# A change to a kernel

A Trainium2 kernel in raw Bass. Each change is traced through the code before it is run; then its result is given, and at the end why.

## The inputs

From the reference program:

~~~python
kernel_name = 'mk_prb_d2_jaxref_r8_0c3c84'
~~~

The reference program's inputs, by name, type and shape:

~~~text
L0_attn_x: float32 [8, 512, 128]
L0_attn_Q: float32 [64, 128, 16]
L0_attn_K: float32 [64, 128, 16]
L0_attn_V: float32 [64, 128, 16]
L0_attn_W: float32 [128, 64, 16]
L0_ffn_router_weight: float32 [32, 128]
L0_ffn_e_score_bias: float32 [32]
L0_ffn_gate_up_proj: float32 [32, 128, 128]
L0_ffn_down_proj: float32 [32, 128, 64]
L0_ffn_shared_gate_w: float32 [128, 128]
L0_ffn_shared_up_w: float32 [128, 128]
L0_ffn_shared_down_w: float32 [128, 128]
L1_attn_norm_w: float32 [128]
L1_attn_Wq: float32 [128, 128]
L1_attn_Wk: float32 [128, 64]
L1_attn_Wv: float32 [128, 64]
L1_attn_Wo: float32 [128, 128]
L1_attn_gate: float32 []
L1_attn_log_temperature: float32 []
L1_ffn_qweights: int32 [6, 128, 128]
L1_ffn_scales: float32 [6, 128, 8]
L1_ffn_biases: float32 [6, 128]
L1_ffn_lora_a: float32 [6, 32, 128]
L1_ffn_lora_b: float32 [6, 128, 32]
L1_ffn_ln_gamma: float32 [3, 128]
L1_ffn_ln_beta: float32 [3, 128]
~~~

## The kernel

This version passes the check below. Parts that the changes do not touch are left out, as marked.

~~~python
from contextlib import ExitStack
import concourse.bass as bass
from concourse import mybir
F32 = mybir.dt.float32
F32R = mybir.dt.float32r
BF16 = mybir.dt.bfloat16
I32 = mybir.dt.int32
U32 = mybir.dt.uint32
ACT = mybir.ActivationFunctionType
ALU = mybir.AluOpType
AX = mybir.AxisListType.X
P = 128
B, T, D = 8, 512, 128
TILES = T // P
H0, DQ = 16, 64
PAIRS = H0 // 2
E, I, TOPK = 32, 64, 6
UNITS = 1 + E // 2
H1, KV1, HD1 = 4, 2, 32
QKV1 = (H1 + 2 * KV1) * HD1
R, GROUP, NLIN = 32, 16, 6
BLOCKS = NLIN // 2
EPS = 1e-5
EPS_RMS = 1e-6
EPS_L2 = 1e-12
NORM_MIN = 1e-12
NEG = -1e30
GONE = -3e38
TAKEN = 3e38
SCALE0 = (DQ / D) / DQ
OUT0 = 1.0 / H0
G = 4
ROUNDS0 = B * PAIRS
TT = B * TILES
LNS = 1 + BLOCKS
STEPS = BLOCKS * G
CHUNKS = [[3], [2, 0], [1]]
NCH = len(CHUNKS)
SCORE_BANK = [0, 2, 0]
SCORE_COL = {3: 0, 2: 0, 0: 384, 1: 0}
# ... lines 41 to 48 stand in the diff
def split_matmul(nc, out, lhs, rhs, start, stop, **kw):
    (lh, ll), (rh, rl) = lhs, rhs
    nc.tensor.matmul(out, lh, rh, start=start, stop=False, **kw)
    nc.tensor.matmul(out, lh, rl, start=False, stop=False, **kw)
    return nc.tensor.matmul(out, ll, rh, start=False, stop=stop, **kw)
class Chain:
    def __init__(self, eng, sem, base):
        self.eng, self.sem, self.base, self.n = eng, sem, base, 0
    def step(self, ins):
        ins.then_inc(self.sem, 1)
        self.n += 1
        self.eng.wait_ge(self.sem, self.base + self.n)
        return self
def build(nc, a, out_dram):
    with ExitStack() as ctx:
        def sb(name, shape, dt=F32):
            return ctx.enter_context(nc.sbuf_tensor(name, shape, dt))
        def sem(name):
            return ctx.enter_context(nc.semaphore(name))
        x_all = sb("x_all", [P, B, TILES, D])
# ... lines 69 to 78 left out
        rw_raw = sb("rw_raw", [P, E])
        rw_hi = sb("rw_hi", [P, E], F32R)
        rw_lo = sb("rw_lo", [P, E], F32R)
        ebias = sb("ebias", [P, E])
# ... lines 83 to 105 left out
        xt_hi = sb("xt_hi", [P, 2, T], F32R)
        xt_lo = sb("xt_lo", [P, 2, T], F32R)
# ... lines 108 to 114 left out
        rrow = sb("rrow", [P, RROWS, T])
        pt = sb("pt", [P, 2, TILES, TILES, P])
        yt = sb("yt", [P, PAIRS, T])
        rl, rexp, comb = (sb(n, [P, TILES, E]) for n in ("rl", "rexp", "comb"))
# ... lines 119 to 121 left out
        corr, left = (sb(n, [P, TILES, E + 2]) for n in ("corr", "left"))
        route_sum = sb("route_sum", [P, 2, TILES])
        crow = sb("crow", [P, CROWS, T])
# ... lines 125 to 144 left out
        qw = probs[:, 0:NLIN * D].rearrange("p (n d) -> p n d", n=NLIN).bitcast(I32)
        qs, bias_raw = (probs[:, k * NLIN * D:(k + 1) * NLIN * D].rearrange("p (n d) -> p n d", n=NLIN) for k in (1, 2))
        la, lb = (flat_pt[0:R, k * NLIN * D:(k + 1) * NLIN * D].rearrange("p (n d) -> p n d", n=NLIN) for k in (0, 1))
        lora = flat_pt[:, 2 * NLIN * D:3 * NLIN * D]
        room = [v_all[:, :, :].rearrange("p t n -> p (t n)"), room0[:, :], room1[:, :], flat_yt]
        def rows(v):
            return v.rearrange("p (t n) -> p t n", t=TILES)
        xn1 = [rows(room[g][:, 0:T]) for g in range(G)]
        ht = [room[g][:, T:2 * T] for g in range(G)]
        gt = [room[g][:, 2 * T:3 * T] for g in range(G)]
        zn = [rows(room[g][:, 3 * T:4 * T]) for g in range(G)]
        qkv1 = [rows(room[g][:, 4 * T:6 * T]) for g in range(G)]
        kn1 = [rows(room[g][:, 6 * T:7 * T]) for g in range(G)]
        y1t = [room[g][:, 7 * T:8 * T] for g in range(G)]
        QK = (H1 + KV1) * HD1
        sq1 = [rows(room[g][:, 6 * T:6 * T + TILES * QK]) for g in range(G)]
        psum = ctx.enter_context(nc.psum_tensor("psum", [P, 8, 512], F32))
        bank = [psum[:, i, :] for i in range(8)]
        TURN_BANK = [4, 5, 4, 5, 4]
        SUMS = bank[5]
        ACC = bank[7]
# ... lines 166 to 171 stand in the diff
            return ROUNDS0 + n - n // G
        x_loaded = [sem(f"x_loaded{i}") for i in range(B)]
# ... lines 174 to 180 stand in the diff
        ident_ready = sem("ident_ready")
        mask_ready = sem("mask_ready")
        pool_setup = sem("pool_setup")
        wqkv_hi_ready = sem("wqkv_hi_ready")
        wqkv_lo_ready = sem("wqkv_lo_ready")
        rw_hi_ready = sem("rw_hi_ready")
        rw_lo_ready = sem("rw_lo_ready")
        gu_hi_ready = sem("gu_hi_ready")
        gu_lo_ready = sem("gu_lo_ready")
        act_setup = sem("act_setup")
        lora_done = sem("lora_done")
        lora_taken = sem("lora_taken")
        lin_ready = sem("lin_ready")
        dve_chain = sem("dve_chain")
        var_ready = sem("var_ready")
        rstd_ready = sem("rstd_ready")
        row_ready = sem("row_ready")
        tr_done = sem("tr_done")
        xt_hi_ready = sem("xt_hi_ready")
# ... lines 200 to 202 left out
        rl_ready = sem("rl_ready")
# ... lines 204 to 208 left out
        crow_loaded = [sem(f"crow_loaded{i}") for i in range(CROWS)]
# ... lines 210 to 227 left out
        rrow0_loaded = [sem(f"rrow0_loaded{i}") for i in range(RROWS)]
# ... lines 229 to 239 left out
        rows_ready = sem("rows_ready")
# ... lines 241 to 253 left out
        gt_ready = sem("gt_ready")
        f_done = sem("f_done")
        h_ready = sem("h_ready")
        ffn_done = sem("ffn_done")
        ffn_ready = sem("ffn_ready")
        stored = sem("stored")
        sums = nc.dram_tensor("sums", (B, PAIRS, 2, TILES * P), F32).ap()
        weights = nc.dram_tensor("weights", (B, E, TILES * P), F32).ap()
        def max_count(n, c):
            return n * NCH + ([1, 2, 3] if n < ROUNDS0 and n % PAIRS == 0 else [1, 3, 2])[c]
        exp_count = max_count
        def turn_count(n, s):
            return n * TURNS + [1, 2, 5, 4, 3][s]
        def turned_rows(n):
            return pt1 if n >= ROUNDS0 and n % 2 else pt
        block = ctx.enter_context(nc.Block())
        x_v = a["x"].rearrange("b (t p) d -> b p t d", p=P)
# ... lines 271 to 277 stand in the diff
        late_loads = [
            (down[:, :, :], a["down"]), (w_out0[:, :, :], a["w_out0"]),
            (wqkv1[:, :], a["wqkv1"]), (norm_w[:, :], a["norm_w"]), (wo1[:, :], a["wo1"]),
            (gate1[:, :], a["gate1"].partition_broadcast(P)), (temp1[:, 0:1], a["temp1"].partition_broadcast(P)),
# ... lines 282 to 288 stand in the diff
        def _(sp):
            def load_x(b):
                sp.dma_start(x_all[:, b, :, :], x_v[b, :, :, :]).then_inc(x_loaded[b], 16)
            wqkv_v = a["wqkv"].rearrange("p (a b n) -> p a b n", a=3, n=P)
            load_x(0)
            for i, (ab, pairs) in enumerate(WQKV_PIECES):
                sp.dma_start(wqkv_raw[:, ab, pairs, :], wqkv_v[:, ab, pairs, :]).then_inc(wqkv_loaded[i], 16)
                if i == 0:
                    sp.dma_start(rw_raw[:, :], a["router"]).then_inc(router_loaded, 16)
                    sp.dma_start(ebias[:, :], a["ebias"].partition_broadcast(P)).then_inc(router_loaded, 16)
            sp.dma_start(gu_raw[:, :, :], a["gu"]).then_inc(gu_loaded, 16)
            for dst, src in late_loads:
                sp.dma_start(dst, src).then_inc(w_loaded, 16)
            for b in range(1, B):
                load_x(b)
            def store_weights(b):
                sp.wait_ge(combt_ready, b + 1)
                sp.dma_start(weights[b, :, :].rearrange("e (t q) -> (e t) q", q=P), combt).then_inc(combt_stored, 16)
                sp.wait_ge(combt_stored, 16 * (b + 1))
            def spread_weights(b, u):
                m = b * (UNITS - 1) + u - 1
                if m >= CROWS:
                    sp.wait_ge(hm_ready, m - CROWS + 1)
                for h in range(2):
                    sp.dma_start(crow[h * I:(h + 1) * I, m % CROWS, :],
                                 weights[b, 2 * (u - 1) + h, :].partition_broadcast(I)).then_inc(crow_loaded[m % CROWS], 16)
            def store_sums(b):
                sp.wait_ge(rinv0_copied, b + 1)
                sp.dma_start(sums[b, :, :, :].rearrange("p h (t q) -> (p h t) q", q=P), rinv0_rows).then_inc(rinv0_stored, 16)
            def spread_sums0(b, p):
                n = b * PAIRS + p
                if n >= RROWS:
                    sp.wait_ge(y_divided, n - RROWS + 1)
                for h in range(2):
                    sp.dma_start(rrow[h * DQ:(h + 1) * DQ, p % RROWS, :], sums[b, p, h, :].partition_broadcast(DQ)).then_inc(rrow0_loaded[p % RROWS], 16)
            for b in range(B):
                store_weights(b)
                for u in range(1, 1 + CROWS):
                    spread_weights(b, u)
# ... lines 328 to 342 stand in the diff
                sp.wait_ge(rows_ready, b + 1)
                sp.dma_start(out_v[b, :, :, :], x_all[:, b, :, :]).then_inc(stored, 16)
            sp.wait_ge(stored, 16 * B)
        @block.gpsimd
        def _(pool):
            setup = Chain(pool, pool_setup, 0)
            pool.memset(mhalf[:, :], -0.5).then_inc(pool_setup, 1)
            setup.n += 1
            setup.step(pool.memset(ident[:, :], 0.0))
            pool.affine_select(out=ident[:, :], in_=ident[:, :], compare_op=ALU.not_equal, fill=1.0, base=0,
                               pattern=[[-1, P]], channel_multiplier=1).then_inc(ident_ready, 1)
            def inv_sqrt0(b):
                s = slice(b * TILES, (b + 1) * TILES)
                pool.wait_ge(var_ready, b + 1)
                pool.tensor_tensor(rstd[:, s], var[:, s], mhalf[:, s], ALU.pow).then_inc(rstd_ready, 1)
            def causal_pieces(later, hide, k):
                for h in range(P // k):
# ... lines 360 to 368 left out
            pool.memset(corr[:, :, E:E + 2], GONE).then_inc(mask_ready, 1)
# ... lines 370 to 376 left out
            def divide_batch(b):
                for p in range(PAIRS):
                    n = b * PAIRS + p
                    pool.wait_ge(rrow0_loaded[n % RROWS], 32 * (n // RROWS + 1))
                    pool.wait_ge(y_ready, n + 1)
                    pool.tensor_tensor(yt[:, p, :], yt[:, p, :], rrow[:, p % RROWS, :], ALU.mult).then_inc(y_divided, 1)
# ... lines 383 to 388 left out
            def second_layer_weights():
# ... lines 390 to 395 left out
                pool.wait_ge(w1_loaded, W1_LOADS)
                for part in range(3):
                    rest = slice(32 * part, 32 * part + 32) if part else slice(0, P)
                    for k in range(part):
                        if k:
                            setup.step(pool.tensor_copy(bias_bf[rest, :, :], bias_raw[rest, :, :]))
                        setup.step(pool.tensor_tensor(bias_raw[rest, :, :], bias_raw[rest, :, :], bias_bf[rest, :, :], ALU.subtract))
                    setup.step(pool.tensor_copy(bias_bf[rest, :, :], bias_raw[rest, :, :]))
                setup.step(pool.tensor_copy(lin[:, :, :], qw))
# ... lines 405 to 409 left out
            def inv_sqrt1(b):
                s = slice(b * TILES, (b + 1) * TILES)
                pool.wait_ge(x1_var_ready, b + 1)
                setup.step(pool.tensor_tensor(rstd[:, s], var[:, s], mhalf[:, s], ALU.pow))
                pool.tensor_tensor(nmr[:, s], nmean[:, s], rstd[:, s], ALU.mult)
                setup.step(pool.tensor_tensor(rsmall[:, 1, s], rstd[:, s], rstd[:, s], ALU.mult))
                setup.step(pool.tensor_tensor(rsmall[:, 1, s], rsmall[:, 1, s], mv[:, s, 1], ALU.mult))
                setup.step(pool.tensor_scalar(rsmall[:, 1, s], rsmall[:, 1, s], EPS_RMS, None, ALU.add))
                pool.tensor_tensor(rsmall[:, 0, s], rsmall[:, 1, s], mhalf[:, s], ALU.pow).then_inc(x1_rstd_ready, 1)
            for b in range(B):
                if b < B - 1:
# ... lines 421 to 424 left out
                else:
                    inv_sqrt1(b - 1)
            for q in range(GROUPS):
# ... lines 428 to 458 left out
                inv_sqrt(0, 3)
                add_rows1(2)
                inv_sqrt(1, 0)
                norm_qk(0)
                inv_sqrt(1, 1)
                add_rows1(0)
                inv_sqrt(1, 2)
                inv_sqrt(1, 3)
                inv_norms(1, 0)
                add_rows1(3)
                inv_sqrt(2, 0)
                inv_sqrt(2, 1)
                inv_norms(1, 1)
                inv_sqrt(2, 2)
                inv_sqrt(2, 3)
                norm_qk(1)
                for g in range(2, G):
# ... lines 476 to 485 stand in the diff
                        pool.tensor_tensor(y1t[g], y1t[g], rrow[:, 0, :], ALU.mult).then_inc(y_divided, 1)
        @block.scalar
        def _(act):
            def load_table(func):
# ... lines 490 to 503 stand in the diff
                act.activation(gu_hi[:, u, :], gu_raw[:, u, :], ACT.Copy).then_inc(gu_hi_ready, 1)
            def second_layer_weights():
                act.wait_ge(w_loaded, W_LOADS)
                act.activation(wqkv1[:, :], wqkv1[:, :], ACT.Copy, scale=norm_w[:, 0:1])
                act.activation(wo1[:, :], wo1[:, :], ACT.Copy, scale=gate1[:, 0:1]).then_inc(act_setup, 1)
                act.wait_ge(lora_done, 1)
                act.activation(lora[:, 0:512], bank[4], ACT.Copy).then_inc(lora_taken, 1)
                act.activation(lora[:, 512:NLIN * D], bank[5][:, 0:NLIN * D - 512], ACT.Copy).then_inc(lora_taken, 1)
            def router_exps(b):
                act.wait_ge(rl_ready, b + 1)
                act.activation(rexp[:, :, :], rl[:, :, :], ACT.Exp).then_inc(rexp_done, 1)
            def copy_xt(b):
                act.wait_ge(tr_done, b + 1)
                act.activation(xt_hi[:, b % 2, :], bank[4], ACT.Copy).then_inc(xt_hi_ready, 1)
            def exps(rnd, c):
                act.wait_ge(max_ready, max_count(rnd, c))
                for t in CHUNKS[c]:
# ... lines 521 to 525 left out
            def take_values(b, fills):
                for f in fills:
                    t, half = f // VHALVES, f % VHALVES
                    act.wait_ge(v_done, b * FILLS + f + 1)
                    act.activation(v_all[:, t, half * 512:(half + 1) * 512], bank[4 + f % 2], ACT.Copy).then_inc(v_taken, 1)
            def round_q(n, scale):
                act.wait_ge(qk_done, n * 2 + 1)
                act.activation(qk_hi[:, n % 2, 0, :], qk_banks(n)[0], ACT.Copy, scale=scale).then_inc(qk_hi_ready, 1)
            def round_k(n):
                act.wait_ge(qk_done, n * 2 + 2)
                act.activation(qk_hi[:, n % 2, 1, :], qk_banks(n)[1], ACT.Copy).then_inc(qk_hi_ready, 1)
            def take_tile1(rnd):
                act.wait_ge(turned, turn_count(rnd, 4))
                act.activation(turned_rows(rnd)[:, :, 0:2, 1, :], bank[TURN_BANK[4]].rearrange("p (h j q) -> p h j q", h=2, q=P), ACT.Copy).then_inc(pt4_ready, 1)
            def take_sums1(n):
                act.wait_ge(sums_turned, n + 1)
                act.wait_ge(y_divided, ROUNDS0 + n)
                act.activation(rrow[:, 0, :], SUMS, ACT.Copy).then_inc(rrow_ready, 1)
            def take_sums0(b):
                act.wait_ge(rinv0_turned, b + 1)
                act.activation(rinv0_rows, SUMS[0:PAIRS * 2 * TILES, 0:P], ACT.Copy).then_inc(rinv0_copied, 1)
            def copy_y(n):
                act.wait_ge(y_done, n + 1)
                act.activation(yt[:, n % PAIRS, :], bank[6], ACT.Copy).then_inc(y_ready, 1)
# ... lines 550 to 554 left out
            def copy_combt(b):
                act.wait_ge(combt_done, b + 1)
                act.activation(combt, bank[7][:, 0:P], ACT.Copy).then_inc(combt_ready, 1)
            def first_layer(b):
# ... lines 559 to 562 left out
                for p in range(PAIRS):
# ... lines 564 to 566 left out
                    if p < PAIRS - 1:
                        round_q(n + 1, SCALE0)
# ... lines 569 to 583 left out
                    if b == 0 and p == len(GU_PIECES):
                        act.wait_ge(w_loaded, W_LOADS)
                        act.activation(w_out0[:, :, :], w_out0[:, :, :], ACT.Copy, scale=OUT0).then_inc(act_setup, 1)
                take_tile1(b * PAIRS + PAIRS - 1)
                for u in range(UNITS):
                    silu(b * UNITS + u, u)
                    if b == B - 1 and u == ROWS_AFTER:
                        act.wait_ge(y_done, ROUNDS0)
                        norm_rows1(0, 0)
                    if u == 1:
                        copy_y(b * PAIRS + PAIRS - 1)
                        take_sums0(b)
                    if b < B - 1:
                        if u == ROWS_AFTER:
                            copy_xt(b + 1)
                        if u == QK_AFTER:
                            round_q((b + 1) * PAIRS, SCALE0)
                            round_k((b + 1) * PAIRS)
                        if b == 0 and u == LORA_AFTER:
                            second_layer_weights()
                        if V_AFTER <= u < V_AFTER + FILLS // 2:
                            take_values(b + 1, range(2 * (u - V_AFTER), 2 * (u - V_AFTER) + 2))
            def norm_rows1(n0, g):
                act.wait_ge(x1_rstd_ready, n0 + g + 1)
                for t in range(TILES):
                    k = (n0 + g) * TILES + t
                    last = act.activation(xn1[g][:, t, :], x_all[:, n0 + g, t, :], ACT.Identity, scale=rstd[:, k:k + 1], bias=nmr[:, k:k + 1])
# ... lines 611 to 616 stand in the diff
            act.wait_ge(gu_done, B * UNITS)
            norm_rows1(0, 1)
            norm_rows1(0, 2)
            load_table(ACT.Gelu)
            def take_ht(q, g):
                act.wait_ge(tr1_done[g], q + 1)
                act.activation(ht[g], bank[g], ACT.Copy).then_inc(ht_ready[g], 1)
            take_ht(0, 0)
            take_ht(0, 1)
            for q in range(GROUPS):
                n0 = q * G
                def take_qkv1(g):
                    act.wait_ge(qkv1_done, n0 + g + 1)
                    act.wait_ge(x1_rstd_ready, n0 + g + 1)
                    o = psum[:, 6:8, :].rearrange("p b n -> p (b n)")
                    for t in range(TILES):
                        k = (n0 + g) * TILES + t
                        last = act.activation(qkv1[g][:, t, :], o[:, t * QKV1:(t + 1) * QKV1], ACT.Copy, scale=rsmall[:, 0, k:k + 1])
# ... lines 635 to 677 left out
                def copy_y1(g):
                    act.wait_ge(y_done, ROUNDS0 + n0 + g + 1)
                    act.activation(y1t[g], bank[6], ACT.Copy).then_inc(y_ready, 1)
                for r in range(2 * G + 1):
# ... lines 682 to 694 left out
                    if r == 2 * G:
                        load_table(ACT.Gelu)
                        if q + 1 < GROUPS:
# ... lines 698 to 704 left out
                if q + 1 < GROUPS:
                    take_ht(q + 1, 1)
        @block.vector
        def _(dve):
# ... lines 709 to 719 left out
                dve.tensor_scalar(var[:, s], mv[:, s, 1], EPS, None, ALU.add).then_inc(var_ready, 1)
            def norm_rows(b, dst):
                dve.wait_ge(rstd_ready, b + 1)
                for t in range(TILES):
                    last = dve.tensor_scalar(dst[:, t, :], x_all[:, b, t, :], mv_b[:, b, t, 0:1], rstd_b[:, b, t:t + 1],
                                             ALU.subtract, ALU.mult)
                last.then_inc(row_ready, 1)
            def split_xt(b):
                dve.wait_ge(xt_hi_ready, b + 1)
                dve.tensor_tensor(xt_lo[:, b % 2, :], bank[4], xt_hi[:, b % 2, :].bitcast(F32), ALU.subtract).then_inc(xt_lo_ready, 1)
            def split_wqkv(i):
                ab, pairs = WQKV_PIECES[i]
                dve.wait_ge(wqkv_hi_ready, i + 1)
                dve.tensor_tensor(wqkv_lo[:, ab, pairs, :], wqkv_raw[:, ab, pairs, :], wqkv_hi[:, ab, pairs, :].bitcast(F32),
                                  ALU.subtract).then_inc(wqkv_lo_ready, 1)
            def over_experts(v):
                return v.unsqueeze(2).to_broadcast([P, TILES, E])
# ... lines 737 to 743 stand in the diff
                    dve.wait_ge(rinv0_stored, 16 * b)
                dve.tensor_tensor(rl[:, :, :], lg, over_experts(sm), ALU.add).then_inc(rl_ready, 1)
            def route_probabilities(b):
                dve.wait_ge(rexp_done, b + 1)
                chain.step(dve.tensor_reduce(sm, rexp[:, :, :], AX, ALU.add))
                chain.step(dve.reciprocal(ri, sm))
                chain.step(dve.tensor_tensor(rl[:, :, :], rexp[:, :, :], over_experts(ri), ALU.mult))
                chain.step(dve.tensor_tensor(chosen, rl[:, :, :], ebias[:, :].unsqueeze(1).to_broadcast([P, TILES, E]), ALU.add))
            def route_top():
                for t in range(TILES):
                    last = dve.max(top8[:, t, :], corr[:, t, 0:E])
                chain.step(last)
                chain.step(dve.memset(top8[:, :, TOPK:8], GONE))
            def route_mark():
                dve.wait_ge(mask_ready, 1)
                for t in range(TILES):
                    last = dve.match_replace(left[:, t, :], top8[:, t, :], corr[:, t, :], TAKEN)
                chain.step(last)
            def route_weights(b):
                if b:
                    dve.wait_ge(combt_stored, 16 * b)
                chain.step(dve.tensor_tensor(comb[:, :, :], left[:, :, 0:E], chosen, ALU.not_equal))
# ... lines 766 to 771 left out
            def route(b, p):
# ... lines 773 to 782 left out
                if p == 6 and b < B - 1:
                    stats0(b + 1)
                if p == 7 and b < B - 1:
                    variances0(b + 1)
            def rest_q(n, scale):
                dve.wait_ge(qk_hi_ready, n * 2 + 1)
                dve.scalar_tensor_tensor(qk_lo[:, n % 2, 0, :], qk_banks(n)[0], scale, qk_hi[:, n % 2, 0, :].bitcast(F32),
                                         ALU.mult, ALU.subtract).then_inc(qk_lo_ready, 1)
            def rest_k(n):
                dve.wait_ge(qk_hi_ready, n * 2 + 2)
                dve.tensor_tensor(qk_lo[:, n % 2, 1, :], qk_banks(n)[1], qk_hi[:, n % 2, 1, :].bitcast(F32), ALU.subtract).then_inc(qk_lo_ready, 1)
# ... lines 794 to 800 left out
                for t in CHUNKS[c]:
                    b, o = SCORE_BANK[c], SCORE_COL[t]
                    last = dve.tensor_reduce(mneg_h[:, :, t], psum[:, b:b + 2, o:o + P * (t + 1)], AX, ALU.max, negate=True)
                last.then_inc(max_ready, 1)
            def invert_sums(rnd):
                p = rnd % PAIRS
                dst = rinv0[:, p * 2 * TILES:(p + 1) * 2 * TILES]
                if rnd >= ROUNDS0:
                    dst = rinv1[:, rnd % 2 * 2 * TILES:(rnd % 2 + 1) * 2 * TILES]
                    if rnd % 2 == 0 and rnd > ROUNDS0:
                        dve.wait_ge(spread_ready, (rnd - ROUNDS0) // 2)
                dve.wait_ge(exp_done, rnd * NCH + NCH)
                dve.reciprocal(dst, rsum[:, rnd % 2, :]).then_inc(rinv_ready, 1)
            stats0(0)
            variances0(0)
            split_wqkv(0)
            norm_rows(0, xn)
# ... lines 818 to 827 stand in the diff
                last = dve.tensor_tensor((sg if u else hm)[:, u % 2, :], sg[:, u % 2, :], UNIT_BANKS[u % 2][1], ALU.mult)
                last.then_inc(su_done, 1)
            def hidden(b, u):
                m = b * (UNITS - 1) + u - 1
                dve.wait_ge(su_done, b * UNITS + u + 1)
                dve.wait_ge(crow_loaded[m % CROWS], 32 * (m // CROWS + 1))
                if u >= 2:
                    dve.wait_ge(down_done, b * UNITS + u - 1)
                dve.tensor_tensor(hm[:, u % 2, :], sg[:, u % 2, :], crow[:, m % CROWS, :], ALU.mult).then_inc(hm_ready, 1)
            def add_rows(b):
                dve.wait_ge(acc_done, b + 1)
                x = x_all[:, b, :, :].rearrange("p t d -> p (t d)")
                dve.tensor_tensor(x, x, ACC, ALU.add).then_inc(x1_ready, 1)
            def end_of_batch(b):
                if b:
                    add_rows(b - 1)
            def first_layer(b):
                for p in range(PAIRS):
                    n = b * PAIRS + p
                    if p == 0:
                        row_maxima(n, 0)
                        row_maxima(n, 1)
                        rest_q(n + 1, SCALE0)
                        end_of_batch(b)
                        row_maxima(n, 2)
                        rest_k(n + 1)
                    else:
# ... lines 855 to 857 left out
                        if p < PAIRS - 1:
                            rest_q(n + 1, SCALE0)
                        take_turned(n - 1, [3, 2])
                        row_maxima(n, 2)
                        if p < PAIRS - 1:
                            rest_k(n + 1)
# ... lines 864 to 868 left out
                for u in range(UNITS):
# ... lines 870 to 874 left out
                    if b < B - 1:
# ... lines 876 to 879 left out
                    if b < B - 1:
# ... lines 881 to 884 left out
                        if u == QK_AFTER:
                            rest_q((b + 1) * PAIRS, SCALE0)
                            rest_k((b + 1) * PAIRS)
            def row_stats(b, src, out_sem):
                s = slice(b * TILES, (b + 1) * TILES)
                for t in range(TILES):
                    last = dve.bn_stats(stats[:, b * TILES + t, :], src[:, t, :])
# ... lines 892 to 897 left out
            def norm_rows1(n0, g):
                dve.wait_ge(x1_rstd_ready, n0 + g + 1)
                for t in range(TILES):
                    k = (n0 + g) * TILES + t
                    last = dve.tensor_scalar(xn1[g][:, t, :], x_all[:, n0 + g, t, :], mv[:, k, 0:1], rstd[:, k:k + 1], ALU.subtract, ALU.mult)
                last.then_inc(row1_ready[g], 1)
            for b in range(B):
# ... lines 905 to 910 left out
            add_rows(B - 1)
            norm_rows1(0, G - 1)
            for q in range(GROUPS):
# ... lines 914 to 942 left out
                rest_q(ROUNDS0 + n0, 1.0)
                stats1(q, 2, 1)
                add_hidden(1, 2)
                rest_k(ROUNDS0 + n0)
# ... lines 947 to 951 left out
                take_ffn(1)
                row_maxima(ROUNDS0 + n0 * 2, 0)
                take_ffn(2)
                take_ffn(3)
                def add_attention(g, n0=n0):
                    dve.wait_ge(rows_done, n0 + g + 1)
                    dve.tensor_tensor(x_all[:, n0 + g, :, :].rearrange("p t d -> p (t d)"), rows1_bank(g), xn1[g].rearrange("p t d -> p (t d)"),
                                      ALU.add).then_inc(rows_ready, 1)
                for r in range(2 * G + 1):
                    n, g, first = ROUNDS0 + n0 * 2 + r, r // 2, r % 2 == 0
                    if first and 1 < g < G:
                        add_attention(g - 2)
                    if r:
                        take_turned(n - 1, range(0, 2))
                    if 0 < r < 2 * G:
                        row_maxima(n, 0)
                    if r:
# ... lines 969 to 974 stand in the diff
                        row_maxima(n, 2)
                    if first and g + 1 < G:
                        rest_k(ROUNDS0 + n0 + g + 1)
                    if r < 2 * G:
                        row_maxima(n, 1)
                    if q == 0 and r == 2:
# ... lines 981 to 989 stand in the diff
                    norm_rows1(n0 + G, G - 2)
                    stats1(q + 1, 0, 0)
                dve.wait_ge(y_done, ROUNDS0 + n0 + G)
                dve.wait_ge(rrow_ready, n0 + G)
                dve.tensor_tensor(y1t[G - 1], bank[6], rrow[:, 0, :], ALU.mult).then_inc(y_divided, 1)
                if q + 1 < GROUPS:
                    stats1(q + 1, 0, 1)
                add_attention(G - 1)
                if q + 1 < GROUPS:
                    dve.wait_ge(rows_ready, n0 + G)
                    norm_rows1(n0 + G, G - 1)
                    stats1(q + 1, 0, 2)
        @block.tensor
        def _(pe):
            mm = nc.tensor.matmul
            K = dict(skip_group_check=True)
            def transpose_rows(dst, src):
                for t in range(TILES):
                    last = nc.tensor.transpose(dst[:, t * P:(t + 1) * P], src[:, t, :], ident[:, :])
# ... lines 1009 to 1015 stand in the diff
                last.then_inc(lora_done, 1)
            def project_qk(n, which):
                x, p = n // PAIRS % 2, n % PAIRS
                for i in which:
                    rb = qk_banks(n)[i]
                    split_matmul(nc, rb, (wqkv_hi[:, i, p, :], wqkv_lo[:, i, p, :]), (xt_hi[:, x, :], xt_lo[:, x, :]), True, True).then_inc(qk_done, 1)
            def project_values(b, fills):
                for f in fills:
                    t, half = f // VHALVES, f % VHALVES
                    if f >= 2:
                        pe.wait_ge(v_taken, b * FILLS + f - 1)
                    else:
                        pe.wait_ge(qk_lo_ready, b * PAIRS * 2 + f + 1)
                        if b == 1:
                            pe.wait_ge(lora_taken, f + 1)
                    c, n = slice(t * P, (t + 1) * P), PAIRS // VHALVES
                    w = [v[:, 2, half * n:(half + 1) * n, :].rearrange("p n m -> p (n m)") for v in (wqkv_hi, wqkv_lo)]
                    split_matmul(nc, bank[4 + f % 2], (xt_hi[:, b % 2, c], xt_lo[:, b % 2, c]), w, True, True).then_inc(v_done, 1)
            def score_chunk(rnd, c, buf, head_rows, later, hide):
                hi, lo = qk_hi[:, buf, :, :], qk_lo[:, buf, :, :]
                k = head_rows[0].stop - head_rows[0].start
                for i, t in enumerate(CHUNKS[c]):
                    w, o = P * (t + 1), SCORE_COL[t]
                    qs_, ks = slice(t * P, (t + 1) * P), slice(0, w)
                    for n, (ql, kl) in enumerate(((hi, hi), (hi, lo), (lo, hi))):
                        for h, r in enumerate(head_rows):
                            mm(bank[SCORE_BANK[c] + h][:, o:o + w], ql[r, 0, qs_], kl[r, 1, ks], start=i == 0 and n == 0, stop=False, **K)
                for t in CHUNKS[c]:
                    o = SCORE_COL[t] + P * t
                    for piece in range(P // k):
                        for h, r in enumerate(head_rows):
# ... lines 1047 to 1049 left out
            def turn_step(rnd, s):
# ... lines 1051 to 1064 left out
                for i, (h, t, j) in enumerate(blocks):
# ... lines 1066 to 1076 left out
            def weigh_values(Y, rnd, heads, m):
                pe.wait_ge(pt4_ready, rnd + 1)
                pe.wait_ge(pt_ready, (rnd + 1) * (TURNS - 1))
                for k in range(TILES):
                    first = max(k, 1)
                    for i, (rows_t, v) in enumerate(heads):
# ... lines 1083 to 1085 left out
                for i, (rows_t, v) in enumerate(heads):
# ... lines 1087 to 1093 left out
            def project_unit(b, u):
# ... lines 1095 to 1099 left out
                for i in range(2):
                    last = split_matmul(nc, UNIT_BANKS[u % 2][i], (gu_hi[:, u, i * P:(i + 1) * P], gu_lo[:, u, i * P:(i + 1) * P]),
                                        (xt_hi[:, b % 2, :], xt_lo[:, b % 2, :]), True, True)
# ... lines 1103 to 1109 left out
                    if b:
                        pe.wait_ge(x1_ready, b)
                for t in range(TILES):
                    last = mm(ACC[:, t * P:(t + 1) * P], hm[:, u % 2, t * P:(t + 1) * P], down[:, u, :], start=(u == 0 and t == 0), stop=False, **K)
                last.then_inc(down_done, 1)
            def project_out(t):
                for p in range(PAIRS):
                    last = mm(ACC[:, t * P:(t + 1) * P], yt[:, p, t * P:(t + 1) * P], w_out0[:, p, :], start=False, stop=(p == PAIRS - 1), **K)
                return last
            def first_rows(b):
                pe.wait_ge(row_ready, b + 1)
                transpose_rows(bank[4], xn).then_inc(tr_done, 1)
            def router_logits(b):
                pe.wait_ge(xt_lo_ready, b + 1)
                if b:
                    pe.wait_ge(rinv0_copied, b)
                if b == 0:
# ... lines 1127 to 1133 stand in the diff
                nc.tensor.transpose(bank[7][:, 0:P], rexp[:, :, :].rearrange("p t e -> p (t e)"), ident[:, :]).then_inc(combt_done, 1)
            def score0(n, c):
                score_chunk(n, c, n % 2, ROWS0, later0, hide0)
            def first_chunks(b):
                n = b * PAIRS
                pe.wait_ge(qk_lo_ready, n * 2 + 2)
                if b:
                    pe.wait_ge(su_done, b * UNITS)
                score0(n, 0)
            def slot(n, head):
                p = n % PAIRS
                if p == 0:
                    head()
                    pe.wait_ge(exp_done, exp_count(n, 0))
# ... lines 1148 to 1153 stand in the diff
                    pe.wait_ge(v_taken, (n // PAIRS + 1) * FILLS)
                turn_step(n - 1, 0)
                turn_step(n - 1, 1)
                if p < PAIRS - 1:
                    pe.wait_ge(y_ready, n - 1) if p > 1 else pe.wait_ge(qk_lo_ready, n * 2 + 1)
                    project_qk(n + 1, [0])
                pe.wait_ge(qk_lo_ready, n * 2 + 2)
                pe.wait_ge(exp_done, exp_count(n - 1, 2))
                score0(n, 0)
                turn_step(n - 1, 4)
                if p < PAIRS - 1:
                    project_qk(n + 1, [1])
                else:
                    turn_weights(n // PAIRS)
                turn_step(n - 1, 3)
                turn_step(n - 1, 2)
                score0(n, 1)
# ... lines 1171 to 1174 left out
            def first_head(b):
# ... lines 1176 to 1185 left out
                project_qk(b * PAIRS + 1, [0])
                if b:
                    project_out(3).then_inc(acc_done, 1)
            def units(b):
# ... lines 1190 to 1199 left out
                turn_sums0(b)
                for u in range(2, UNITS):
                    project_unit(b, u)
                    if b < B - 1:
                        if u == ROWS_AFTER:
                            first_rows(b + 1)
                        if u == LOGITS_AFTER:
                            router_logits(b + 1)
                        if u == QK_AFTER:
                            pe.wait_ge(y_ready, n + 1)
                            pe.wait_ge(rl_ready, b + 2)
                            project_qk((b + 1) * PAIRS, range(2))
                        if b == 0 and u == LORA_AFTER:
                            pe.wait_ge(qk_lo_ready, PAIRS * 2 + 2)
                            add_lora()
                        if V_AFTER <= u < V_AFTER + FILLS // 2:
                            project_values(b + 1, range(2 * (u - V_AFTER), 2 * (u - V_AFTER) + 2))
# ... lines 1217 to 1227 stand in the diff
            pe.wait_ge(mask_ready, 1)
            for b in range(B):
                if b == 1:
                    pe.wait_ge(act_setup, 1)
                for p in range(PAIRS):
                    slot(b * PAIRS + p, lambda: first_head(b))
                if b == 0:
                    pe.wait_ge(gu_lo_ready, len(GU_PIECES))
                    pe.wait_ge(w_loaded, W_LOADS)
                units(b)
            def turn_rows(q, g):
                pe.wait_ge(row1_ready[g], q + 1)
                transpose_rows(bank[g], xn1[g]).then_inc(tr1_done[g], 1)
            def lin_in(q, k, g):
                if k:
                    pe.wait_ge(h_ready, (q * (BLOCKS - 1) + k - 1) * G + g + 1)
                else:
# ... lines 1245 to 1249 left out
            unit_down(B - 1, UNITS - 2)
            pe.wait_ge(su_done, B * UNITS)
            turn_rows(0, 0)
            unit_down(B - 1, UNITS - 1)
# ... lines 1254 to 1265 left out
            for q in range(GROUPS):
# ... lines 1267 to 1276 left out
                def project_qkv(g):
# ... lines 1278 to 1280 left out
                    elif q == 0:
                        pe.wait_ge(y_ready, ROUNDS0)
                        pe.wait_ge(x1_ready, B)
                    else:
                        pe.wait_ge(y_divided, ROUNDS0 + n0)
                        pe.wait_ge(rows_ready, n0 - 1)
# ... lines 1287 to 1365 left out
                for r in range(2 * G + 1):
# ... lines 1367 to 1379 left out
                    if first and 0 < g < G - 1:
                        if g > 1:
                            pe.wait_ge(rows_ready, n0 + g - 1)
                        turn_k(g + 1)
                    if r == 2 * G and q + 1 < GROUPS:
# ... lines 1385 to 1398 left out
                    if r == 2 * G and q + 1 < GROUPS:
                        turn_rows(q + 1, 1)
                    if first and g:
# ... lines 1402 to 1404 left out
                        if r == 2 * G and q + 1 < GROUPS:
# ... lines 1406 to 1409 left out
                if q + 1 < GROUPS:
# ... lines 1411 to 1413 left out
                if q + 1 < GROUPS:
                    lin_in(q + 1, 0, 2)
def kernel(**inputs):
# ... lines 1417 to 1423 left out
    gu = g["L0_ffn_gate_up_proj"].reshape(E // 2, 2, 2, I, D)
    gu = gu.transpose(4, 0, 2, 1, 3).reshape(D, E // 2, 2 * P)
    shared = _np.concatenate([g["L0_ffn_shared_gate_w"], g["L0_ffn_shared_up_w"]], 0).T.reshape(D, 1, 2 * P)
    dn = g["L0_ffn_down_proj"].transpose(0, 2, 1).reshape(E // 2, P, D).transpose(1, 0, 2)
    shared_dn = g["L0_ffn_shared_down_w"].T.reshape(P, 1, D)
    lay = {
# ... lines 1430 to 1441 left out
        "qw": g["L1_ffn_qweights"].transpose(2, 0, 1),
        "qs": g["L1_ffn_scales"].transpose(2, 0, 1),
        "la": g["L1_ffn_lora_a"].transpose(1, 0, 2),
        "lb": g["L1_ffn_lora_b"].transpose(2, 0, 1),
        "bias_col": g["L1_ffn_biases"].T,
        "bias_row": g["L1_ffn_biases"],
# ... lines 1448 to 1456 left out
    out = nc.dram_tensor("out_rows", (B, T, D), F32, kind="ExternalOutput").ap()
# ... lines 1458 to 1460 left out
~~~

## The check

Each version is built for the chip and then run in the instruction-level simulator with its race detector on. The run must end, and the outputs must be finite and agree with the reference within bounds. A version can fail by a data race, a semaphore race, a deadlock, NaN or inf, wrong values, a read of memory that it has not written, or a refusal by the build. The simulator fills memory that was never written with NaN and refuses most reads of bytes that still belong to an earlier tile. The race detector takes semaphore waits and drains, with what follows from them, as order. Queue order serves between TensorE's matmuls and transposes, except in the row-tile case below; on another engine it does not order a compute instruction's write after an earlier compute instruction's read, whatever the distance. It also counts as data races, when nothing orders them, two engines on one PSUM bank and 32-partition quadrant, reads included; two matmuls from different row tiles of one tiling mode into one bank and quadrant; and two Pool instructions in which different Q7 cores both read or both write the same 16 partitions, the cores being counted from each operand's start partition. A wait on an engine's compute instruction covers its earlier compute instructions. Most reads of SBUF or PSUM bytes last written under another tensor's name are refused, padding included.

## Change 1, to the kernel above

~~~diff
--- before.py
+++ after.py
@@ -41,8 +41,8 @@
 TURNS = 5
 VHALVES = H0 * DQ // 512
 FILLS = TILES * VHALVES
-RROWS = 4
-CROWS = 3
+RROWS = 3
+CROWS = 4
 ROUNDS1 = B * 2
 PROB = {3: 0, 2: 512, 0: 896, 1: 1024}
 HALF = 1280
@@ -166,6 +166,8 @@
         UNIT_BANKS = [bank[0:2], bank[2:4]]
         def qk_banks(n):
             return (bank[4], bank[5]) if n < ROUNDS0 and n % PAIRS == 0 else (bank[6], bank[7])
+        def logits_bank(b):
+            return bank[5] if b else bank[7]
         def rows1_bank(g):
             return bank[3] if g == G - 1 else bank[7]
         def copied1(n):
@@ -174,7 +176,7 @@
         wqkv_loaded = [sem(f"wqkv_loaded{i}") for i in range(3)]
         router_loaded = sem("router_loaded")
         gu_loaded = sem("gu_loaded")
-        w1_room = sem("w1_room")
+        lora_loaded = sem("lora_loaded")
         w1_loaded = sem("w1_loaded")
         w1_taken = sem("w1_taken")
         w_loaded = sem("w_loaded")
@@ -271,7 +273,7 @@
         out_v = out_dram.rearrange("b (t p) d -> b p t d", p=P)
         GROUPS = B // G
         NORM_AFTER, STATS1_AFTER, ROWS_AFTER, LOGITS_AFTER, QK_AFTER, V_AFTER = 1, 3, 5, 7, 9, 12
-        SUMS_AFTER = 6
+        SUMS_AFTER = [2, 3, 5, 6, 8, 9, 11, 12]
         LORA_AFTER = 11
         GU_PIECES = [slice(0, 5), slice(5, 9), slice(9, 13), slice(13, UNITS)]
         WQKV_PIECES = [(slice(0, 2), slice(0, 1)), (slice(2, 3), slice(0, PAIRS)), (slice(0, 2), slice(1, PAIRS))]
@@ -282,7 +284,8 @@
             (bias_col[:, :], a["bias_col"]), (ln_g[:, :], a["ln_g"]), (ln_b[:, :], a["ln_b"]),
         ]
         W_LOADS = 16 * len(late_loads)
-        w1_loads = [(qw, a["qw"]), (la, a["la"]), (lb, a["lb"]), (bias_raw, a["bias_row"].partition_broadcast(P))]
+        lora_loads = [(la, a["la"]), (lb, a["lb"])]
+        w1_loads = [(qw, a["qw"]), (bias_raw, a["bias_row"].partition_broadcast(P))]
         w1_loads += [(qs[g * GROUP:(g + 1) * GROUP, :, :], a["qs"][g, :, :].partition_broadcast(GROUP)) for g in range(D // GROUP)]
         W1_LOADS = 16 * len(w1_loads)
         @block.sync
@@ -328,15 +331,16 @@
                 store_sums(b)
                 spread_weights(b, 1 + CROWS)
                 sp.wait_ge(rinv0_stored, 16 * (b + 1))
-                for p in range(RROWS):
-                    spread_sums0(b, p)
                 for u in range(2, UNITS):
                     if u + CROWS < UNITS:
                         spread_weights(b, u + CROWS)
-                    if RROWS <= u - SUMS_AFTER + RROWS < PAIRS:
-                        spread_sums0(b, u - SUMS_AFTER + RROWS)
+                    if u in SUMS_AFTER:
+                        spread_sums0(b, SUMS_AFTER.index(u))
                     if b == 0:
                         sp.wait_ge(y_done, PAIRS)
+                        if u == 2:
+                            for dst, src in lora_loads:
+                                sp.dma_start(dst, src).then_inc(lora_loaded, 16)
                         for dst, src in w1_loads[2 * (u - 2):2 * (u - 1)]:
                             sp.dma_start(dst, src).then_inc(w1_loaded, 16)
             for b in range(B):
@@ -476,10 +480,10 @@
                     inv_norms(g, 0)
                     inv_norms(g, 1)
                     norm_qk(g)
-                if q == 0:
-                    inv_sqrt1(B - 1)
                 for g in range(G):
                     spread_sums1(n0 + g)
+                    if q == 0 and g == 2:
+                        inv_sqrt1(B - 1)
                     if g < G - 1:
                         pool.wait_ge(rrow_ready, n0 + g + 1)
                         pool.wait_ge(y_ready, copied1(n0 + g + 1))
@@ -490,14 +494,16 @@
                 act.activation(table_out[:, :], mhalf[:, 0:1], func)
             act.wait_ge(pool_setup, 1)
             load_table(ACT.Exp)
-            for i, (ab, pairs) in enumerate(WQKV_PIECES):
+            def high_wqkv(i):
+                ab, pairs = WQKV_PIECES[i]
                 act.wait_ge(wqkv_loaded[i], 16)
                 act.activation(wqkv_hi[:, ab, pairs, :], wqkv_raw[:, ab, pairs, :], ACT.Copy).then_inc(wqkv_hi_ready, 1)
-                if i == 0:
-                    act.wait_ge(router_loaded, 32)
-                    act.activation(rw_hi[:, :], rw_raw[:, :], ACT.Copy).then_inc(rw_hi_ready, 1)
-                    act.wait_ge(tr_done, 1)
-                    act.activation(xt_hi[:, 0, :], bank[4], ACT.Copy).then_inc(xt_hi_ready, 1)
+            high_wqkv(0)
+            act.wait_ge(router_loaded, 32)
+            act.activation(rw_hi[:, :], rw_raw[:, :], ACT.Copy).then_inc(rw_hi_ready, 1)
+            act.wait_ge(tr_done, 1)
+            act.activation(xt_hi[:, 0, :], bank[4], ACT.Copy).then_inc(xt_hi_ready, 1)
+            high_wqkv(1)
             def split_gu(k):
                 u = GU_PIECES[k]
                 act.wait_ge(gu_loaded, 16)
@@ -611,6 +617,7 @@
                 last.then_inc(row1_ready[g], 1)
             round_q(0, SCALE0)
             round_k(0)
+            high_wqkv(2)
             take_values(0, range(FILLS))
             for b in range(B):
                 first_layer(b)
@@ -737,7 +744,7 @@
             sm, ri = route_sum[:, 0, :], route_sum[:, 1, :]
             chosen = corr[:, :, 0:E]
             def take_logits(b):
-                lg = bank[5][:, 0:TILES * E].rearrange("p (t e) -> p t e", e=E)
+                lg = logits_bank(b)[:, 0:TILES * E].rearrange("p (t e) -> p t e", e=E)
                 dve.wait_ge(logits_done, b + 1)
                 chain.step(dve.tensor_reduce(sm, lg, AX, ALU.max, negate=True))
                 if b:
@@ -818,10 +825,10 @@
             dve.wait_ge(rw_hi_ready, 1)
             dve.tensor_tensor(rw_lo[:, :], rw_raw[:, :], rw_hi[:, :].bitcast(F32), ALU.subtract).then_inc(rw_lo_ready, 1)
             split_xt(0)
+            split_wqkv(1)
+            rest_q(0, SCALE0)
+            rest_k(0)
             take_logits(0)
-            rest_q(0, SCALE0)
-            split_wqkv(1)
-            rest_k(0)
             split_wqkv(2)
             def gate(n, u):
                 dve.wait_ge(silu_done, n + 1)
@@ -969,6 +976,9 @@
                         invert_sums(n - 1)
                     if first and g + 1 < G:
                         rest_q(ROUNDS0 + n0 + g + 1, 1.0)
+                    if q + 1 < GROUPS and r == 2 * G:
+                        dve.wait_ge(rows_ready, n0 + 2)
+                        norm_rows1(n0 + G, 1)
                     if r:
                         take_turned(n - 1, [3, 2])
                     if r < 2 * G:
@@ -981,9 +991,8 @@
                         dve.wait_ge(x1_ready, B)
                         row_stats(B - 1, x_all[:, B - 1, :, :], x1_var_ready)
                     if q + 1 < GROUPS and r == 2 * G - 1:
-                        dve.wait_ge(rows_ready, n0 + 2)
-                        for k in range(2):
-                            norm_rows1(n0 + G, k)
+                        dve.wait_ge(rows_ready, n0 + 1)
+                        norm_rows1(n0 + G, 0)
                 add_attention(G - 2)
                 if q + 1 < GROUPS:
                     dve.wait_ge(rows_ready, n0 + G - 1)
@@ -1009,7 +1018,7 @@
                 return last
             pe.wait_ge(ident_ready, 1)
             def add_lora():
-                pe.wait_ge(w1_loaded, W1_LOADS)
+                pe.wait_ge(lora_loaded, 16 * len(lora_loads))
                 o = psum[:, 4:6, :].rearrange("p b n -> p (b n)")
                 for i in range(NLIN):
                     last = mm(o[:, i * D:(i + 1) * D], la[:, i, :], lb[:, i, :], start=True, stop=True)
@@ -1127,7 +1136,7 @@
                     pe.wait_ge(rw_lo_ready, 1)
                 for t in range(TILES):
                     c = slice(t * P, (t + 1) * P)
-                    last = split_matmul(nc, bank[5][:, t * E:(t + 1) * E], (xt_hi[:, b % 2, c], xt_lo[:, b % 2, c]), (rw_hi[:, :], rw_lo[:, :]), True, True)
+                    last = split_matmul(nc, logits_bank(b)[:, t * E:(t + 1) * E], (xt_hi[:, b % 2, c], xt_lo[:, b % 2, c]), (rw_hi[:, :], rw_lo[:, :]), True, True)
                 last.then_inc(logits_done, 1)
             def turn_weights(b):
                 pe.wait_ge(comb_ready, b + 1)
@@ -1148,6 +1157,8 @@
                     score0(n, 2)
                     if n:
                         pe.wait_ge(x1_ready, n // PAIRS)
+                    else:
+                        pe.wait_ge(rl_ready, 1)
                     project_qk(n + 1, [1])
                     return
                 if p == 1:
@@ -1217,11 +1228,9 @@
                     unit_down(b, u - 2)
             first_rows(0)
             pe.wait_ge(xt_lo_ready, 1)
+            pe.wait_ge(wqkv_lo_ready, 1)
+            project_qk(0, range(2))
             router_logits(0)
-            pe.wait_ge(wqkv_lo_ready, 1)
-            project_qk(0, [0])
-            pe.wait_ge(rl_ready, 1)
-            project_qk(0, [1])
             pe.wait_ge(wqkv_lo_ready, 2)
             project_values(0, range(FILLS))
             pe.wait_ge(wqkv_lo_ready, 3)
~~~

### Trace

1. Hunks in order.
   - `RROWS` 4→3, `CROWS` 3→4: slot counts of `rrow` and `crow`, and lengths of the lists `rrow0_loaded` and `crow_loaded`.
   - `logits_bank(b)`: batch 0 logits go to bank 7, others to bank 5.
   - `w1_room` semaphore replaced by `lora_loaded`.
   - `SUMS_AFTER` becomes a list of eight units. `la`, `lb` leave `w1_loads` for `lora_loads`.
   - SP loop: the first `RROWS` spreads are no longer issued up front; lora loads are issued at u == 2.
   - Pool: `inv_sqrt1(B - 1)` moves inside the g loop.
   - ACT: `high_wqkv` split into three calls, the last after `round_k(0)`.
   - DVE: `take_logits` takes its bank from b; prologue reordered; second-layer `norm_rows1` calls split in two.
   - PE: `add_lora` wait, logits bank, `rl_ready` wait in slot 0, prologue reordered.

2. Space. `rrow` has one slot of 512 fp32 fewer (2048 bytes per partition) and `crow` one more. The total is unchanged.

3. `crow` with 4 slots. Writer: `crow[..., m % CROWS, :]` on `crow_loaded[m % CROWS]`, with `m = b * (UNITS - 1) + u - 1`. Reader: the same m, `dve.wait_ge(crow_loaded[m % CROWS], 32 * (m // CROWS + 1))`. First trip m=0: slot 0, wait 32. m=4: slot 0, wait 64, and the writer waits `hm_ready >= 1`, so m=0 was consumed. m=16 (b=1, u=1): slot 0, wait 160, the fifth load of that slot. Writer and reader use one index, so slot and semaphore match with any slot count. Per batch the SP issues u=1..4, then 5, then u+4 for u=2..12, giving 6..16. All sixteen are covered.

4. PSUM in the prologue. `first_rows(0)` fills bank 4. ACT and DVE read it for `xt_hi` and `xt_lo`, and PE waits `xt_lo_ready >= 1` before `project_qk(0, range(2))` writes banks 4 and 5. Logits for b=0 go to bank 7. Its next printed PE writer is `project_qk(1, [1])` in slot 0, preceded by `pe.wait_ge(rl_ready, 1)`. `rl_ready` is incremented by the last DVE read of `lg`. `project_values` f=0 and f=1 wait `qk_lo_ready` 1 and 2, after the rests read banks 4 and 5. Closed.

5. Does the new prologue cycle? ACT: `high_wqkv(0)`, rw, xt, `high_wqkv(1)`, `round_q(0)`, `round_k(0)`, `high_wqkv(2)`. DVE: `split_wqkv(1)` needs `wqkv_hi_ready` 2, given before `round_q`. The rests need `qk_hi_ready`, given after `qk_done`, which PE produces with only `wqkv_lo_ready` 1. `take_logits(0)` needs PE logits, which need `rw_lo_ready`, already signalled. `split_wqkv(2)` needs `wqkv_hi_ready` 3. No cycle.

6. Lora loads. SP waits `y_done >= 8` before the two loads, and `add_lora` waits `lora_loaded >= 32`, which is both complete. `w1_loads` now has 2 + 8 = 10 entries, issued two at a time for u=2..6. Pool waits `W1_LOADS` = 160. Counts match.

7. `rrow` with 3 slots. Writer: `n = b * PAIRS + p`, `if n >= RROWS: sp.wait_ge(y_divided, n - RROWS + 1)`, then the DMA to `rrow[..., p % RROWS, :]` incrementing `rrow0_loaded[p % RROWS]`. Reader in `divide_batch`: `pool.wait_ge(rrow0_loaded[n % RROWS], 32 * (n // RROWS + 1))`, then a read of `rrow[:, p % RROWS, :]`. Is n % 3 equal to p % 3? n = 8b + p, and 8 is a multiple of 4 but not of 3, so this holds only where b % 3 == 0.

8. Batch 0: p = n. Slot 0 is loaded by p=0,3,6 (semaphore ends at 96), slot 1 by p=1,4,7 (96), slot 2 by p=2,5 (64). Each reader waits on the semaphore of its own slot: n=7 waits `rrow0_loaded[1] >= 96`. The writer of p=3 waits `y_divided >= 1`, so slot 0 is free. Batch 0 is sound.

9. Batch 1, n=8, p=0. SP writes slot 0 and raises `rrow0_loaded[0]` from 96 to 128. Pool waits `rrow0_loaded[2] >= 32 * (8 // 3 + 1) = 96`. That semaphore stands at 64 and gets 96 only from p=2 of batch 1. Pool then reads `rrow[:, 0, :]`. Does anything order the p=0 DMA before that read? SP issues p=0 at u=2, p=1 at u=3, p=2 at u=5. Its printed waits in between are `hm_ready` and `y_divided`, neither of which is a completion of the p=0 DMA. The DMA page of the Trainium skill says DMAs from one issuing engine do not complete in order, and only the full semaphore count shows landing. The other wait, `y_ready`, comes from ACT copying bank 6. The first printed wait on `rrow0_loaded[0]` for 128 is at n=9, after the read. The write of slot 0 and the Pool read are likely unordered.

10. Further on. n=9 waits `rrow0_loaded[0] >= 128` and reads slot 1, whose own load is on semaphore 1: likely unordered again. After n=8, SP may issue p=3 (n=11, `y_divided >= 9`) onto `rrow0_loaded[0]` while n=8 has not waited on p=0's own semaphore, so n=9's wait might be met by a mixture of increments. This possible semaphore fault comes after the read of step 9.

11. Does the count ever become unreachable? n=14 waits `rrow0_loaded[2] >= 32 * 5 = 160`. By the end of batch 1 that semaphore has four loads, 128. The next is p=2 of batch 2, behind `store_sums(2)`. Pool would have to divide pairs 6 and 7 of batch 1 for batch 2 to advance through the output projection; the exact PE wait is left out, but a hang here is likely. It lies six divisions after the read of step 9.

12. Remaining places. Pool's moved `inv_sqrt1(B - 1)` feeds `x1_rstd_ready`, with consumers in later groups; the lines between are partly left out. DVE's `norm_rows1(n0 + G, 0)` waits `rows_ready >= n0 + 1` and reuses `xn1[0]` after `add_attention(0)` has read it. `norm_rows1(n0 + G, 1)` waits `n0 + 2`. Both counts match their rows.

13. Weighing. The certain fault is the mismatch between `n % RROWS` and `p % RROWS`, harmless for 4 and wrong for 3. It is met first at n=8, where Pool reads slot 0 under slot 2's semaphore: likely a data race between a DMA write and a Pool read. The possible semaphore race at n=9 and the probable deadlock at n=14 follow. The forecast is a data race, with the hang as the main alternative should the stop be reported instead.

Verdict before the run: it fails with a data race (chance of passing: 2 in 100).

### Result

The version deadlocked.

~~~text
DeadlockException: Deadlock detected!
simulate(): machine quiescent with 64 timeline(s) still parked — deadlock:
  core 0 I-1873: parked on SemWait { wait: SyncWait { sync_type: semaphore, id: 155, ant_name: Some("max_ready"), wait_mode: sem_ge_imm, wait_value: Some(49), wait_reg: None }, receive_overhead_ns: 8 }
  core 0 I-253: parked on SemWait { wait: SyncWait { sync_type: semaphore, id: 143, ant_name: Some("combt_ready"), wait_mode: sem_ge_imm, wait_value: Some(3), wait_reg: None }, receive_overhead_ns: 0 }
  core 0 I-4419: parked on SemWait { wait: SyncWait { sync_type: semaphore, id: 154, ant_name: Some("scored"), wait_mode: sem_ge_imm, wait_value: Some(49), wait_reg: None }, receive_overhead_ns: 7 }
[cut]
~~~

## Why change 1 failed

Another version passed the same check. Against the failing version:

~~~diff
--- before.py
+++ after.py
@@ -41,8 +41,8 @@
 TURNS = 5
 VHALVES = H0 * DQ // 512
 FILLS = TILES * VHALVES
-RROWS = 3
-CROWS = 4
+RROWS = 4
+CROWS = 3
 ROUNDS1 = B * 2
 PROB = {3: 0, 2: 512, 0: 896, 1: 1024}
 HALF = 1280
~~~

The cause is two indices for one slot. SP loads `rrow[..., p % RROWS, :]` and increments `rrow0_loaded[p % RROWS]`. Pool waits `rrow0_loaded[n % RROWS]` for `32 * (n // RROWS + 1)`, with `n = b * PAIRS + p` and `PAIRS` 8. The two agree for every batch only if `RROWS` divides 8.

With 3, semaphore 2 is raised only by p=2 and p=5, so by 64 per batch: 128 after batch 1. Pool's waits for n=8 to n=13 are all reachable (96, 128, 128, 128, 160, 160). At n=14 it waits for `rrow0_loaded[2] >= 160` and stops. SP's `y_divided` waits for n=14 and n=15 (12 and 13) are met, so it goes on to `store_weights(2)`, parked on `combt_ready` 3 as the message shows. `max_ready` 49 and `scored` 49 are chunk 0 of round 16, the start of batch 2. PE likely stands on a wait for divided rows; that line is not printed.

`RROWS = 4` in the one hunk cures this: 8 is a multiple of 4, so both indices coincide. The hunk also sets `CROWS` back to 3, but `crow` is indexed by the same m on both sides, so its slot count is not at fault. The rule comes from the code. The printed part of the message does not show Pool's wait on `rrow0_loaded[2]`, but its three waits fit a stop there. A chip would hang too, since no increment to 160 can come.

The trace in hindsight. Step 13 went wrong. It ranked the read at n=8 first and called the stop at n=14 a "probable deadlock", though step 11 had already recounted 128 against 160. The counts are the same on every schedule. It was assumed that the read of step 9 is unordered. The printed `store_sums(b)`, which precedes `spread_sums0`, and the need of `project_out` for all eight divided `yt` rows made the hang nearly certain.

The message reports neither, though Pool had passed both with the race detector on. In the passing version each reader waits on its own slot's semaphore. Steps 3, 6, 7 and 8 recount correctly.

To carry over. When a ring's slot count changes, check that writer and waiter pick the semaphore by the same index, and that a per-batch index matches a running one only if the count divides the batch length. Then total the increments per semaphore against each wait.
